# Second feed-forward product by seven block products, softmax maximum and exponential taken from PSUM, and the steady step and tail re-ordered

A Trainium2 kernel in Tile, reviewed for correctness before it was run.

## The reference

~~~python
import numpy as np
import jax
import jax.numpy as jnp
def _softmax(x, axis=-1):
    return jax.nn.softmax(x, axis=axis)
def _gelu(x):
    return jax.nn.gelu(x, approximate=True)
def _silu(x):
    return jax.nn.silu(x)
def _sigmoid(x):
    return jax.nn.sigmoid(x)
def _layernorm(x, axis=-1, eps=1e-05):
    m = jnp.mean(x, axis=axis, keepdims=True)
    v = jnp.var(x, axis=axis, keepdims=True)
    return (x - m) / jnp.sqrt(v + eps)
def _scatter_add(tgt, idx, src, axis=0):
    return tgt.at[idx].add(src)
def _segment_sum(src, seg, n):
    return jax.ops.segment_sum(src, seg, n)
kernel_name = 'mk_xattn_seq_d1_seqx_r4_28c815'
def setup_inputs(seed: int=0):
    np.random.seed(seed)
    _w = jnp.asarray
    def _rec_inputs():
        import jax
        import jax.numpy as jnp
        _rk = jax.random.key(seed)
        x = -0.0002928 + 1 * jax.random.normal(jax.random.fold_in(_rk, 1), (128, 128, 256), jnp.float32)
        _lenS = 128 - jax.random.randint(jax.random.fold_in(_rk, 7), (128,), 0, max(1, 128 // 4) + 1, jnp.int32)
        _lenS2 = 128 - jax.random.randint(jax.random.fold_in(_rk, 8), (128,), 0, max(1, 128 // 4) + 1, jnp.int32)
        _ctx_1024P = jax.random.normal(jax.random.fold_in(_rk, 11), (128, 16, 256), jnp.float32)
        _ctx_1024c = jax.random.dirichlet(jax.random.fold_in(_rk, 511), 0.3 * jnp.ones((16,), jnp.float32), (128, 128))
        _ctx_1024t = jnp.einsum('bsk,bkd->bsd', _ctx_1024c, _ctx_1024P)
        _ctx_1024t = _ctx_1024t * jax.lax.rsqrt(jnp.mean(jnp.square(_ctx_1024t)) + 1e-12) * 0.953939
        ctx_1024 = -1.39393e-06 + 0.999914 * (_ctx_1024t + 0.3 * jax.random.normal(jax.random.fold_in(_rk, 611), (128, 128, 256), jnp.float32))
        return (x, ctx_1024)
    x, ctx_1024 = _rec_inputs()
    def _L0_xattn_setup():
        import jax, jax.numpy as jnp
        import numpy as np
        D_MODEL = 256
        N_HEADS = 16
        D_K = D_MODEL // N_HEADS
        D_FF = 1024
        B, S = (2, 512)
        LN_EPS = 1e-05
        NEG_INF = -1e+30
        def layer_norm(x, g, b):
            mu = jnp.mean(x, axis=-1, keepdims=True)
            var = jnp.mean(jnp.square(x - mu), axis=-1, keepdims=True)
            return (x - mu) * jax.lax.rsqrt(var + LN_EPS) * g + b
        key = jax.random.key(seed)
        ks = jax.random.split(key, 16)
        sd = 0.02
        inp = {'query': jax.random.normal(ks[0], (B, S, D_MODEL), jnp.float32), 'key': jax.random.normal(ks[1], (B, S, D_MODEL), jnp.float32), 'values': jax.random.normal(ks[2], (B, S, D_MODEL), jnp.float32), 'Wq': jax.random.normal(ks[3], (D_MODEL, D_MODEL), jnp.float32) * sd, 'bq': jnp.zeros((D_MODEL,), jnp.float32), 'Wk': jax.random.normal(ks[4], (D_MODEL, D_MODEL), jnp.float32) * sd, 'bk': jnp.zeros((D_MODEL,), jnp.float32), 'Wv': jax.random.normal(ks[5], (D_MODEL, D_MODEL), jnp.float32) * sd, 'bv': jnp.zeros((D_MODEL,), jnp.float32), 'Wo': jax.random.normal(ks[6], (D_MODEL, D_MODEL), jnp.float32) * sd, 'bo': jnp.zeros((D_MODEL,), jnp.float32), 'ln1_g': jnp.ones((D_MODEL,), jnp.float32), 'ln1_b': jnp.zeros((D_MODEL,), jnp.float32), 'W1': jax.random.normal(ks[7], (D_MODEL, D_FF), jnp.float32) * sd, 'b1': jnp.zeros((D_FF,), jnp.float32), 'W2': jax.random.normal(ks[8], (D_FF, D_MODEL), jnp.float32) * sd, 'b2': jnp.zeros((D_MODEL,), jnp.float32), 'ln2_g': jnp.ones((D_MODEL,), jnp.float32), 'ln2_b': jnp.zeros((D_MODEL,), jnp.float32), 'mask': 0}
        return inp
    _L0_xattn_all = _L0_xattn_setup()
    _L0_xattn_in = {k: v for k, v in _L0_xattn_all.items() if k in ('Wq', 'bq', 'Wk', 'bk', 'Wv', 'bv', 'Wo', 'bo', 'ln1_g', 'ln1_b', 'W1', 'b1', 'W2', 'b2', 'ln2_g', 'ln2_b')}
    del _L0_xattn_all
    return {'x': x, 'ctx_1024': ctx_1024, 'L0_xattn_Wq': _L0_xattn_in['Wq'], 'L0_xattn_bq': _L0_xattn_in['bq'], 'L0_xattn_Wk': _L0_xattn_in['Wk'], 'L0_xattn_bk': _L0_xattn_in['bk'], 'L0_xattn_Wv': _L0_xattn_in['Wv'], 'L0_xattn_bv': _L0_xattn_in['bv'], 'L0_xattn_Wo': _L0_xattn_in['Wo'], 'L0_xattn_bo': _L0_xattn_in['bo'], 'L0_xattn_ln1_g': _L0_xattn_in['ln1_g'], 'L0_xattn_ln1_b': _L0_xattn_in['ln1_b'], 'L0_xattn_W1': _L0_xattn_in['W1'], 'L0_xattn_b1': _L0_xattn_in['b1'], 'L0_xattn_W2': _L0_xattn_in['W2'], 'L0_xattn_b2': _L0_xattn_in['b2'], 'L0_xattn_ln2_g': _L0_xattn_in['ln2_g'], 'L0_xattn_ln2_b': _L0_xattn_in['ln2_b']}
def reference(x, ctx_1024, L0_xattn_Wq, L0_xattn_bq, L0_xattn_Wk, L0_xattn_bk, L0_xattn_Wv, L0_xattn_bv, L0_xattn_Wo, L0_xattn_bo, L0_xattn_ln1_g, L0_xattn_ln1_b, L0_xattn_W1, L0_xattn_b1, L0_xattn_W2, L0_xattn_b2, L0_xattn_ln2_g, L0_xattn_ln2_b):
    import jax
    import jax.numpy as jnp
    def _L0_xattn_ref(query, key, values, Wq, bq, Wk, bk, Wv, bv, Wo, bo, ln1_g, ln1_b, W1, b1, W2, b2, ln2_g, ln2_b, mask):
        import jax, jax.numpy as jnp
        import numpy as np
        D_MODEL = 256
        N_HEADS = 16
        D_K = D_MODEL // N_HEADS
        D_FF = 1024
        B, S = (2, 512)
        LN_EPS = 1e-05
        NEG_INF = -1e+30
        def layer_norm(x, g, b):
            mu = jnp.mean(x, axis=-1, keepdims=True)
            var = jnp.mean(jnp.square(x - mu), axis=-1, keepdims=True)
            return (x - mu) * jax.lax.rsqrt(var + LN_EPS) * g + b
        b, s, d = query.shape
        q = (query @ Wq + bq).reshape(b, s, N_HEADS, D_K).transpose(0, 2, 1, 3)
        k = (key @ Wk + bk).reshape(b, s, N_HEADS, D_K).transpose(0, 2, 1, 3)
        v = (values @ Wv + bv).reshape(b, s, N_HEADS, D_K).transpose(0, 2, 1, 3)
        scores = jnp.einsum('bhqd,bhkd->bhqk', q, k) / jnp.sqrt(jnp.float32(D_K))
        i = jnp.arange(s)[:, None]
        j = jnp.arange(s)[None, :]
        allowed = j < i + mask
        scores = jnp.where(allowed, scores, NEG_INF)
        attn = jax.nn.softmax(scores, axis=-1)
        if mask == 0:
            attn = attn.at[:, :, 0, :].set(0.0)
        ctx = jnp.einsum('bhqk,bhkd->bhqd', attn, v)
        ctx = ctx.transpose(0, 2, 1, 3).reshape(b, s, d)
        attn_out = ctx @ Wo + bo
        x = layer_norm(query + attn_out, ln1_g, ln1_b)
        ffn = jax.nn.relu(x @ W1 + b1) @ W2 + b2
        out = layer_norm(x + ffn, ln2_g, ln2_b)
        return out
    x = _L0_xattn_ref(x, ctx_1024, ctx_1024, L0_xattn_Wq, L0_xattn_bq, L0_xattn_Wk, L0_xattn_bk, L0_xattn_Wv, L0_xattn_bv, L0_xattn_Wo, L0_xattn_bo, L0_xattn_ln1_g, L0_xattn_ln1_b, L0_xattn_W1, L0_xattn_b1, L0_xattn_W2, L0_xattn_b2, L0_xattn_ln2_g, L0_xattn_ln2_b, 0)
    return x
_drawn_inputs = setup_inputs
def setup_inputs(seed=0):
    import zlib
    import numpy as np
    out = dict(_drawn_inputs(seed))
    spreads = {'L0_xattn_bq': (0.0, 0.8),
     'L0_xattn_bk': (0.0, 0.8),
     'L0_xattn_bv': (0.0, 0.1),
     'L0_xattn_bo': (0.0, 0.1),
     'L0_xattn_ln1_g': (1.0, 0.2),
     'L0_xattn_ln1_b': (0.0, 0.1),
     'L0_xattn_b1': (0.0, 0.1),
     'L0_xattn_b2': (0.0, 0.1),
     'L0_xattn_ln2_g': (1.0, 0.2),
     'L0_xattn_ln2_b': (0.0, 0.1)}
    factors = {'L0_xattn_Wq': 8.0, 'L0_xattn_Wk': 8.0}
    for name, (base, spread) in spreads.items():
        noise = np.random.default_rng([zlib.crc32(name.encode()), seed]).standard_normal(out[name].shape)
        drawn = base * np.exp(spread * noise) if base else spread * noise
        out[name] = jnp.asarray(drawn.astype(out[name].dtype))
    for name, factor in factors.items():
        out[name] = (out[name] * factor).astype(out[name].dtype)
    return out
~~~

## The kernel before

This version passed the check below.

~~~python
from contextlib import ExitStack
import concourse.bass as bass
import concourse.tile as tile
from concourse import mybir
from concourse.masks import make_identity
from concourse._compat import with_exitstack
F32 = mybir.dt.float32
AF = mybir.ActivationFunctionType
ALU = mybir.AluOpType
AX = mybir.AxisListType
P = 128
NEG_INF = -1e30
LN_EPS = 1e-5
@with_exitstack
def tile_cross_attention_block(
    ctx: ExitStack,
    tc: tile.TileContext,
    x: bass.AP,
    c: bass.AP,
    Wq: bass.AP,
    Wk: bass.AP,
    Wv: bass.AP,
    Wo: bass.AP,
    W1: bass.AP,
    W2: bass.AP,
    bq: bass.AP,
    bk: bass.AP,
    b1: bass.AP,
    bv: bass.AP,
    bo: bass.AP,
    b2: bass.AP,
    ln1_g: bass.AP,
    ln1_b: bass.AP,
    ln2_g: bass.AP,
    ln2_b: bass.AP,
    out: bass.AP,
):
    nc = tc.nc
    B, S, D = x.shape
    assert S == P
    DFF = W1.shape[1]
    H = 16
    DK = D // H
    KC = D // P
    FC = DFF // P
    TP = 2 * P
    NS = P // 32
    HH = H // 2
    NP = B // 2
    HP = P // 2
    QSCALE = 1.0 / DK ** 0.5
    ET = mybir.EngineType
    ctx.enter_context(
        tc.manual_schedule(engines={ET.PE, ET.DVE, ET.Activation, ET.Pool, ET.SP})
    )
    const = ctx.enter_context(tc.tile_pool(name="const", bufs=1))
    loads = ctx.enter_context(tc.tile_pool(name="loads", bufs=3))
    proj = ctx.enter_context(tc.tile_pool(name="proj", bufs=2))
    soft = ctx.enter_context(tc.tile_pool(name="soft", bufs=1))
    ffn = ctx.enter_context(tc.tile_pool(name="ffn", bufs=2))
    small = ctx.enter_context(tc.tile_pool(name="small", bufs=2))
    dram = ctx.enter_context(
        tc.tile_pool(name="dram", bufs=2, space=bass.MemoryType.DRAM)
    )
    psum = ctx.enter_context(tc.tile_pool(name="psum", bufs=1, space=bass.MemoryType.PSUM))
    states = {}
    blocks_of, tokens_of = {}, {}
    def load(ps, both="xc"):
        n = len(ps)
        for which in both:
            src = x if which == "x" else c
            t = loads.tile(
                [P, KC, n * 2 * NS, 32], F32, tag=f"{which}b{n}", name=f"{which}b_{ps[0]}",
                bufs=n,
            )
            blocks = src[2 * ps[0] : 2 * ps[0] + 2 * n].rearrange(
                "b (i t) (k j f) -> j t k (b i) f", t=32, k=KC, f=32
            )
            for j in range(NS):
                nc.sync.dma_start(t[32 * j : 32 * j + 32], blocks[j])
            for u, p in enumerate(ps):
                blocks_of[which, p] = t[:, :, u * 2 * NS : (u + 1) * 2 * NS]
    def load_tokens(g, us=slice(0, 4)):
        if g not in tokens_of:
            tokens_of[g] = loads.tile([P, 4, D], F32, tag="x", name=f"x_{g}", bufs=2)
        nc.sync.dma_start(
            tokens_of[g][:, us], x[4 * g + us.start : 4 * g + us.stop].rearrange("b p d -> p b d")
        )
    def weight(w, name):
        n = w.shape[0] // P
        t = const.tile([P, n, w.shape[1]], F32, tag=name, name=name)
        nc.sync.dma_start(t, w.rearrange("(k p) n -> p k n", p=P))
        return t
    def column(v, name):
        t = const.tile([P, v.shape[1]], F32, tag=name, name=name)
        nc.scalar.dma_start(t, v)
        return t
    def chunks(v, name):
        t = const.tile([P, KC], F32, tag=name, name=name)
        nc.scalar.dma_start(t, v.rearrange("o (k p) -> p (o k)", p=P))
        return t
    def row(v, name):
        t = const.tile([P, v.shape[1]], F32, tag=name, name=name)
        nc.sync.dma_start(t, v.to_broadcast([P, v.shape[1]]))
        return t
    load_tokens(0, slice(0, 2))
    wk = weight(Wk, "wk")
    wq = weight(Wq, "wq")
    c_first = const.tile([P, 4, D], F32, tag="c_first", name="c_first")
    nc.scalar.dma_start(c_first[:, 0:2], c[0:2].rearrange("b p d -> p b d"))
    bk_c = column(bk, "bk_c")
    bq_c = column(bq, "bq_c")
    wv = weight(Wv, "wv")
    load_tokens(0, slice(2, 4))
    nc.sync.dma_start(c_first[:, 2:4], c[2:4].rearrange("b p d -> p b d"))
    power = const.tile([P, 2, 1], F32, tag="power", name="power")
    nc.gpsimd.memset(power, -0.5)
    ident = const.tile([P, P], F32, tag="ident", name="ident")
    make_identity(nc, ident)
    table = const.tile([P, 2, 1], F32, tag="table", name="table")
    nc.scalar.activation(table, power, AF.Exp)
    wo = weight(Wo, "wo")
    bo_r = row(bo, "bo_r")
    bv_c = chunks(bv, "bv_c")
    b1_c = column(b1, "b1_c")
    g1_c = chunks(ln1_g, "g1_c")
    be1_c = chunks(ln1_b, "be1_c")
    load([2, 3])
    w1 = weight(W1, "w1")
    g1_r = row(ln1_g, "g1_r")
    be1_r = row(ln1_b, "be1_r")
    b2_r = row(b2, "b2_r")
    w2 = weight(W2, "w2")
    load_tokens(1)
    load([4, 5])
    g2_r = row(ln2_g, "g2_r")
    be2_r = row(ln2_b, "be2_r")
    be1b_r = const.tile([P, D], F32, tag="be1b_r", name="be1b_r")
    neg = const.tile([P, 2, HP], F32, tag="neg", name="neg")
    nc.gpsimd.memset(neg, 0.0)
    for part in (slice(0, HP), slice(HP, P)):
        nc.gpsimd.affine_select(
            out=neg[part, 1, :], in_=neg[part, 1, :], compare_op=ALU.is_gt, fill=NEG_INF,
            base=0, pattern=[[-1, HP]], channel_multiplier=1,
        )
    one = const.tile([1, P], F32, tag="one", name="one")
    nc.gpsimd.memset(one, 1.0)
    half4 = const.tile([P, 2, NS], F32, tag="half4", name="half4")
    half = const.tile([P, 2], F32, tag="half", name="half")
    nc.gpsimd.memset(half4, 1.0)
    for e in range(2):
        nc.gpsimd.affine_select(
            out=half4[:, e, :], in_=half4[:, e, :], compare_op=ALU.is_ge, fill=0.0,
            base=-DK * e, pattern=[[-32, NS]], channel_multiplier=1,
        )
        nc.gpsimd.affine_select(
            out=half4[:, e, :], in_=half4[:, e, :], compare_op=ALU.is_ge, fill=0.0,
            base=DK * e + DK - 1, pattern=[[32, NS]], channel_multiplier=-1,
        )
    nc.vector.tensor_reduce(half, half4, AX.X, ALU.add)
    vzs, vds = [], []
    for i in range(2):
        vz = const.tile([P, 2, HH, 4, DK], F32, tag=f"vz{i}", name=f"vz{i}")
        nc.gpsimd.memset(vz, 0.0)
        vzs.append(vz)
        vd = const.tile([P, 2, HH, 2, DK], F32, tag=f"vd{i}", name=f"vd{i}")
        nc.gpsimd.memset(vd, 0.0)
        vds.append(vd)
    cxT = const.tile([P, KC, 2, P], F32, tag="cxT", name="cxT")
    nc.gpsimd.memset(cxT, 0.0)
    bov_r = const.tile([P, D], F32, tag="bov_r", name="bov_r")
    turns = [0]
    def at_bank(i, name):
        return psum.tile([P, 512], F32, tag=f"b{i}", name=name)
    def bank(name):
        turns[0] += 1
        return at_bank(4 + turns[0] % 4, name)
    def transposed(src, name):
        pt = bank(name)
        for k in range(KC):
            for s in range(2):
                at = (2 * k + s) * P
                nc.tensor.transpose(
                    pt[:, at : at + P], src[:, s, k * P : (k + 1) * P], ident
                )
        return pt
    def across(dst, src, name, queue):
        n = src.shape[2]
        mid = dram.tile([NS, NS, 32, n], F32, tag=name[: name.index("_")], name=name)
        for i in range(NS):
            queue.dma_start(
                mid[i].rearrange("j b n -> b j n"), src[32 * i : 32 * i + 32]
            )
        queue.dma_start(dst, mid.rearrange("i j b n -> (j b) i n"))
    def tokens(p, which):
        st = states.setdefault(p, {})
        st[which + "T"] = proj.tile([P, KC, TP], F32, tag=which + "T", name=f"{which}T_{p}")
        nc.vector.transpose(
            st[which + "T"], blocks_of.pop((which, p)).rearrange("p k u f -> p k (u f)")
        )
    def add_bo(p):
        st = states[p]
        st["xb"] = proj.tile([P, 2, D], F32, tag="xb", name=f"xb_{p}")
        nc.gpsimd.tensor_tensor(
            st["xb"], tokens_of[p // 2][:, p % 2 * 2 : p % 2 * 2 + 2], bov_r[:, None, :].to_broadcast([P, 2, D]), ALU.add
        )
    def project(w, src, ps):
        for m in range(KC):
            for k in range(KC):
                nc.tensor.matmul(
                    ps[:, m * TP : (m + 1) * TP], w[:, k, m * P : (m + 1) * P], src[:, k, :],
                    start=(k == 0), stop=(k == KC - 1),
                )
        return ps
    def queries(p):
        st = states[p]
        st["qT"] = proj.tile([P, KC, TP], F32, tag="qT", name=f"qT_{p}")
        pq = project(wq, st["xT"], at_bank(4, f"pq_{p}") if p > 3 else bank(f"pq_{p}"))
        for m in range(KC):
            nc.scalar.activation(
                st["qT"][:, m, :], pq[:, m * TP : (m + 1) * TP], AF.Identity,
                bias=bqs_c[:, m : m + 1], scale=QSCALE,
            )
    def keys(p):
        st = states[p]
        st["kT"] = proj.tile([P, KC, 2, TP], F32, tag="kT", name=f"kT_{p}")
        pk = project(wk, st["cT"], at_bank(0, f"pk_{p}") if p > 3 else bank(f"pk_{p}"))
        for m in range(KC):
            for e in range(2):
                nc.scalar.activation(
                    st["kT"][:, m, e, :], pk[:, m * TP : (m + 1) * TP], AF.Identity,
                    bias=bkh[:, m, e : e + 1], scale=half[:, e : e + 1],
                )
    def values(p):
        st = states[p]
        pv = st["pv"] = at_bank(1, f"pv_{p}") if p > 3 else bank(f"pv_{p}")
        for s in range(2):
            for k in range(KC):
                nc.tensor.matmul(
                    pv[:, s * D : (s + 1) * D], st["cT"][:, k, s * P : (s + 1) * P], wv[:, k, :],
                    start=(k == 0), stop=(k == KC - 1),
                )
    def values_out(p):
        st = states[p]
        pv = st.pop("pv")
        st["vz"], st["vd"] = vzs[p % 2], vds[p % 2]
        for s in range(2):
            nc.scalar.copy(
                st["vz"][:, s, :, 0:4:3, :],
                pv[:, s * D : (s + 1) * D].rearrange("p (r e d) -> p r e d", e=2, d=DK),
            )
        for e in range(2):
            nc.scalar.copy(
                st["vd"][e * HP : (e + 1) * HP, :, :, e, :].rearrange("p s r d -> p (s r) d"),
                pv[:HP].rearrange("p (u e d) -> p u e d", e=2, d=DK)[:, :, e, :],
            )
    def wide(name):
        return soft.tile([P, NS * (H + HH) * 32], F32, tag="wide", name=name, bufs=4)
    def room(p, hi):
        st = states[p]
        if "sm" not in st:
            st["sm"] = wide(f"sm_{p}")
        at = H * P if not hi else 0
        n = P if hi else HP
        st["sm", hi] = st["sm"][:, at : at + H * n].rearrange("p (h j) -> p h j", j=n)
        st["nmx", hi] = small.tile([P, H], F32, tag=f"nmx{hi}", name=f"nmx{hi}_{p}")
    def scores(p, hi):
        st = states[p]
        n = P if hi else HP
        sps = [at_bank(r, f"pss{hi}_{p}_{r}") for r in range(NS)]
        for m in range(KC):
            for s in range(2):
                first = s * P
                for r in range(NS):
                    strip = slice(32 * r, 32 * r + 32)
                    nc.tensor.matmul(
                        sps[r][
                            s * HP : (s + 1) * HP, m * 2 * n : (m + 1) * 2 * n
                        ].rearrange("p (e j) -> p e j", e=2),
                        st["qT"][strip, m, first + hi * HP : first + hi * HP + HP],
                        st["kT"][strip, m, :, first : first + n],
                        start=True, stop=True,
                    )
        st["sps", hi] = sps
        room(p, hi)
    def scores_both(p):
        st = states[p]
        for hi in range(2):
            st["sps", hi] = [
                at_bank(r if hi else (6, 7, 4, 5)[r], f"pss{hi}_{p}_{r}") for r in range(NS)
            ]
            room(p, hi)
        one, two = (0, 1), (2, 3)
        for strips, hi, m in (
            (two, 0, 0), (one, 1, 0), (two, 0, 1), (one, 1, 1),
            (two, 1, 0), (two, 1, 1), (one, 0, 0), (one, 0, 1),
        ):
            n = P if hi else HP
            for s in range(2):
                for r in strips:
                    strip, first = slice(32 * r, 32 * r + 32), s * P
                    nc.tensor.matmul(
                        st["sps", hi][r][
                            s * HP : (s + 1) * HP, m * 2 * n : (m + 1) * 2 * n
                        ].rearrange("p (e j) -> p e j", e=2),
                        st["qT"][strip, m, first + hi * HP : first + hi * HP + HP],
                        st["kT"][strip, m, :, first : first + n],
                        start=True, stop=True,
                    )
    def mask(p, hi, rs):
        st = states[p]
        n = P if hi else HP
        no = neg.rearrange("p u j -> p (u j)") if hi else neg[:, 1, :]
        for r in rs:
            nc.vector.tensor_tensor(
                st["sm", hi][:, 4 * r : 4 * r + 4, :],
                st["sps", hi][r][:, : 4 * n].rearrange("p (n j) -> p n j", j=n),
                no[:, None, :].to_broadcast([P, 4, n]),
                ALU.add,
            )
    def maximum(p, hi, part):
        st = states[p]
        n = P if hi else HP
        sm, nmx = st["sm", hi], st["nmx", hi]
        nc.vector.tensor_reduce(nmx[:, part], sm[:, part, :], AX.X, ALU.max, negate=True)
        nc.gpsimd.tensor_tensor(
            sm[:, part, :], sm[:, part, :],
            nmx[:, part, None].to_broadcast([P, part.stop - part.start, n]), ALU.add,
        )
    def exponential(p, hi, part):
        sm = states[p]["sm", hi]
        nc.scalar.activation(sm[:, part, :], sm[:, part, :], AF.Exp)
    ALL, ONE, TWO = slice(0, H), slice(0, HH), slice(HH, H)
    def sums(p, hi, part):
        st = states[p]
        sm = st["sm", hi]
        n = sm.shape[2]
        su = small.tile([P, H], F32, tag=f"su{hi}", name=f"su{hi}_{p}_{part.start}")
        rs = small.tile([P, H], F32, tag=f"rs{hi}", name=f"rs{hi}_{p}_{part.start}")
        su, rs = su[:, part], rs[:, part]
        nc.vector.tensor_reduce(su, sm[:, part, :], AX.X, ALU.add)
        nc.vector.reciprocal(rs, su)
        nc.gpsimd.tensor_tensor(
            sm[:, part, :], sm[:, part, :],
            rs[:, :, None].to_broadcast([P, part.stop - part.start, n]), ALU.mult,
        )
    def turn(p, hi, t):
        st = states[p]
        if "tb" not in st:
            st["tb"] = wide(f"tb_{p}").rearrange("p (j n) -> p j n", j=NS)
        at = (t if hi else 2) * 256
        nc.vector.transpose(
            st["tb"][:, :, at : at + 256].rearrange("p j (n a) -> p n j a", a=32),
            st["sm", hi].rearrange("p h j -> p (h j)")[:, t * 1024 : (t + 1) * 1024].rearrange(
                "p (n j a) -> p n j a", j=NS, a=32
            ),
        )
    def bring(p, queue, which):
        st = states[p]
        if "pT" not in st:
            pT = st["pT whole"] = wide(f"pT_{p}").rearrange("p (i n) -> p i n", i=NS)
            st["pT"] = pT.rearrange("p i (n a) -> p i n a", a=32)
        for u in which:
            i, j = u // NS, u % NS
            queue.dma_start(
                st["pT whole"][32 * j : 32 * j + 32, i, :], st["tb"][32 * i : 32 * i + 32, j, :]
            )
    def turn_on_pe(p, hi, ts):
        st = states[p]
        sm = st["sm", hi].rearrange("p h j -> p (h j)")
        if "pT" not in st:
            pT = wide(f"pT_{p}").rearrange("p (i n) -> p i n", i=NS)
            st["pT"] = pT.rearrange("p i (n a) -> p i n a", a=32)
        for t in ts:
            pt = bank(f"ptp{hi}_{p}_{t}")
            for i in range(4):
                at = (4 * t + i) * P
                nc.tensor.transpose(pt[:, i * P : (i + 1) * P], sm[:, at : at + P], ident)
            n = 4 * t if hi else H + 4 * t
            nc.scalar.copy(
                st["pT"][:, :, n : n + 4, :].rearrange("p i n a -> p n i a"),
                pt.rearrange("p (n i a) -> p n i a", i=NS, a=32),
            )
    def weigh(p):
        st = states[p]
        pT = st.pop("pT")
        pc = at_bank(7, f"pc_{p}") if p > 1 else bank(f"pc_{p}")
        for m in range(KC):
            for s in range(2):
                at = (m * 2 + s) * P
                for j in range(NS):
                    nc.tensor.matmul(
                        pc[32 * j : 32 * j + 32, at : at + HP],
                        st["vd"][:, s, 4 * m + j].rearrange("p e d -> p (e d)"),
                        pT[:, 2 * s : 2 * s + 2, H + 2 * j + m, :],
                        start=True, stop=True,
                    )
            for s in range(2):
                at = (m * 2 + s) * P
                for e in range(2):
                    for j in range(NS):
                        nc.tensor.matmul(
                            pc[32 * j : 32 * j + 32, at + HP : at + P],
                            st["vz"][:, s, 4 * m + j, 2 * e : 2 * e + 2, :].rearrange(
                                "p e d -> p (e d)"
                            ),
                            pT[:, 2 * s : 2 * s + 2, 4 * j + 2 * m + e, :],
                            start=(e == 0), stop=(e == 1),
                        )
        st["pc"] = pc
    def context(p):
        pc = states[p].pop("pc").rearrange("p (u i) -> p u i", i=P)
        nc.scalar.copy(cxT.rearrange("p m s i -> p (m s) i")[:, :, 1:], pc[:, :, 1:])
    def attention_out(p):
        st = states[p]
        po = st["po"] = at_bank(5, f"po_{p}") if p > 1 else bank(f"po_{p}")
        for s in range(2):
            for k in range(KC):
                nc.tensor.matmul(
                    po[:, s * D : (s + 1) * D], cxT[:, k, s, :], wo[:, k, :],
                    start=(k == 0), stop=(k == KC - 1),
                )
    def stats(p, t, i):
        st = states[p]
        mv = st["mv", i] = small.tile([P, 2, 2], F32, tag=f"mv{i}", name=f"mv{i}_{p}")
        for s in range(2):
            bs = small.tile([P, 6], F32, tag="bs", name=f"bs{i}_{p}_{s}", bufs=4)
            nc.vector.bn_stats(bs, t[:, s])
            nc.vector.bn_aggr(mv[:, s], bs)
    def deviation(p, i):
        st = states[p]
        ve = small.tile([P, 2, 1], F32, tag=f"ve{i}", name=f"ve{i}_{p}")
        sd = st["sd", i] = small.tile([P, 2, 1], F32, tag=f"sd{i}", name=f"sd{i}_{p}")
        nc.gpsimd.tensor_scalar(ve, st["mv", i][:, :, 1:2], LN_EPS, None, ALU.add)
        nc.gpsimd.tensor_tensor(sd, ve, power, ALU.pow)
    def attention_sum(p):
        st = states[p]
        t1 = st["t1"] = ffn.tile([P, 2, D], F32, tag="t1", name=f"t1_{p}")
        nc.vector.tensor_tensor(
            t1, st.pop("po").rearrange("p (s d) -> p s d", s=2), st.pop("xb"), ALU.add
        )
    def attention_stats(p):
        stats(p, states[p]["t1"], 1)
        deviation(p, 1)
    def norm1(p):
        st = states[p]
        x1 = st["x1"] = ffn.tile([P, 2, D], F32, tag="x1", name=f"x1_{p}")
        t1, mv, sd = st.pop("t1"), st.pop(("mv", 1)), st.pop(("sd", 1))
        for s in range(2):
            if p != 1:
                nc.scalar.activation(
                    x1[:, s], t1[:, s], AF.Identity, bias=st["nb", 1][:, s], scale=sd[:, s]
                )
                continue
            nc.vector.tensor_scalar(
                x1[:, s], t1[:, s], mv[:, s, 0:1], sd[:, s], ALU.subtract, ALU.mult
            )
    def residual1(p):
        st = states[p]
        x1b = st["x1b"] = ffn.tile([P, 2, D], F32, tag="x1b", name=f"x1b_{p}", bufs=3)
        nc.gpsimd.tensor_tensor(
            x1b, st["x1"], g1_r[:, None, :].to_broadcast([P, 2, D]), ALU.mult
        )
        nc.gpsimd.tensor_tensor(
            x1b, x1b, be1b_r[:, None, :].to_broadcast([P, 2, D]), ALU.add
        )
    def shift(p, i):
        st = states[p]
        nb = st["nb", i] = small.tile([P, 2, 1], F32, tag=f"nb{i}", name=f"nb{i}_{p}")
        for s in range(2):
            nc.gpsimd.tensor_scalar(
                nb[:, s], st["mv", i][:, s, 0:1], st["sd", i][:, s], -1.0, ALU.mult, ALU.mult
            )
    def scale_and_shift(p):
        st = states[p]
        deviation(p, 2)
        shift(p, 2)
    def norm2(p):
        st = states[p]
        t2, sd, nb = st["t2"], st["sd", 2], st["nb", 2]
        for s in range(2):
            nc.scalar.activation(
                t2[:, s], t2[:, s], AF.Identity, bias=nb[:, s], scale=sd[:, s]
            )
    def finish(p):
        t2 = states[p]["t2"]
        nc.gpsimd.tensor_tensor(t2, t2, g2_r[:, None, :].to_broadcast([P, 2, D]), ALU.mult)
        nc.gpsimd.tensor_tensor(t2, t2, be2_r[:, None, :].to_broadcast([P, 2, D]), ALU.add)
    def norm_alone(t2, mean, sd):
        nc.vector.scalar_tensor_tensor(t2, t2, mean, g2_r, ALU.subtract, ALU.mult)
        nc.vector.scalar_tensor_tensor(t2, t2, sd, be2_r, ALU.mult, ALU.add)
    def store(p):
        nc.sync.dma_start(
            out[2 * p : 2 * p + 2].rearrange("b p d -> p b d"), states.pop(p)["t2"]
        )
    b1e_c = const.tile([P, FC], F32, tag="b1e_c", name="b1e_c")
    b1s = const.tile([P, DFF // NS], F32, tag="b1s", name="b1s")
    def fold_norm1():
        ps = bank("ps_b1")
        n = DFF // NS
        for k in range(KC):
            for j in range(NS):
                nc.tensor.matmul(
                    ps[32 * j : 32 * j + 1, :n].rearrange("o (p u) -> o p u", p=P),
                    be1_c[:, k : k + 1],
                    w1[:, k, j * n : (j + 1) * n].rearrange("d (u p) -> d p u", p=P),
                    start=(k == 0), stop=(k == KC - 1),
                )
        for j in range(NS):
            at = slice(32 * j, 32 * j + 1)
            nc.scalar.copy(b1s[at], ps[at, :n])
    def add_b1():
        for j in range(NS):
            nc.sync.dma_start(
                b1e_c[:, 2 * j : 2 * j + 2],
                b1s[32 * j : 32 * j + 1].rearrange("o (p u) -> o p u", p=P),
            )
    def scale_w1():
        for k in range(KC):
            nc.scalar.activation(
                w1[:, k, :], w1[:, k, :], AF.Identity, bias=0.0, scale=g1_c[:, k : k + 1]
            )
    def fold_values():
        ps = bank("ps_bv")
        for k in range(KC):
            nc.tensor.matmul(
                ps[:, :D], bvw[:, k, :], wo[:, k, :], start=(k == 0), stop=False
            )
        nc.tensor.matmul(ps[:, :D], one, bo_r[0:1], start=False, stop=True)
        return ps
    def add_values(ps):
        nc.scalar.copy(bov_r, ps[:, :D])
    def turn_x1(p, queue=nc.sync):
        st = states[p]
        tb = ffn.tile([P, NS, 4 * 32], F32, tag="tbx", name=f"tbx_{p}")
        nc.vector.transpose(
            tb.rearrange("p j (u a) -> p u j a", a=32),
            st["x1"].rearrange("p s (k j a) -> p (s k) j a", k=KC, a=32),
        )
        x1T = ffn.tile([P, NS, 4 * 32], F32, tag="x1T", name=f"x1T_{p}")
        across(x1T, tb, f"x1t_{p}", queue)
        st["x1T"] = x1T.rearrange("p i (s k a) -> p s i k a", s=2, k=KC)
    def turn_x1_on_pe(p):
        st = states[p]
        x1T = ffn.tile([P, NS, 4 * 32], F32, tag="x1T", name=f"x1T_{p}")
        st["x1T"] = x1T.rearrange("p i (s k a) -> p s i k a", s=2, k=KC)
        pt = transposed(st["x1"], f"ptn_{p}").rearrange(
            "p (k s i a) -> p k s i a", k=KC, s=2, i=NS
        )
        for k in range(KC):
            if p == 0:
                nc.scalar.activation(
                    st["x1T"][:, :, :, k, :], pt[:, k], AF.Identity,
                    bias=be1_c[:, k : k + 1], scale=g1_c[:, k : k + 1],
                )
            else:
                nc.scalar.copy(st["x1T"][:, :, :, k, :], pt[:, k])
    def hidden(p, fs, between=None):
        st = states[p]
        if fs[0] == 0:
            st["hT"] = ffn.tile([P, FC, TP], F32, tag="hT", name=f"hT_{p}", bufs=1)
        for f in fs[::2]:
            if p == 0:
                ph = bank(f"ph_{p}_{f}")
            else:
                ph = at_bank((2, 3, 4, 0)[f // 2], f"ph_{p}_{f}")
            for i in range(2):
                for k in range(KC):
                    nc.tensor.matmul(
                        ph[:, i * TP : (i + 1) * TP].rearrange("p (s i a) -> p s i a", s=2, a=32),
                        w1[:, k, (f + i) * P : (f + i + 1) * P], st["x1T"][:, :, :, k, :],
                        start=(k == 0), stop=(k == KC - 1),
                    )
            for i in range(2):
                nc.scalar.activation(
                    st["hT"][:, f + i, :], ph[:, i * TP : (i + 1) * TP], AF.Relu,
                    bias=(b1e_c if p else b1_c)[:, f + i : f + i + 1], scale=1.0,
                )
            if between:
                between(f)
    def second(p, s, fs=range(FC), pad=0):
        st = states[p]
        if s == 0 and fs[0] == 0:
            st["py"] = at_bank(6, f"py_{p}")
        for f in fs:
            nc.tensor.matmul(
                st["py"][:, s * D : (s + 1) * D], st["hT"][:, f, s * P : (s + 1) * P],
                w2[:, f, :], start=(f == 0), stop=(f == FC - 1),
            )
            for _ in range(pad):
                nc.tensor.nop(hint="pad", nofuse=True)
    def second_sum(p):
        st = states[p]
        t2 = st["t2"] = ffn.tile([P, 2, D], F32, tag="t2", name=f"t2_{p}")
        nc.vector.tensor_tensor(
            t2, st.pop("py").rearrange("p (s d) -> p s d", s=2), st.pop("x1b"), ALU.add
        )
    warm = bank("warm")
    for i in range(12):
        nc.tensor.transpose(warm[:, i % 4 * P : (i % 4 + 1) * P], ident, ident)
    states[0] = {}
    for which, first in (("c", c_first[:, 0:2]), ("x", tokens_of[0][:, 0:2])):
        st = states[0]
        st[which + "T"] = proj.tile([P, KC, TP], F32, tag=which + "T", name=f"{which}T_0")
        pt = transposed(first, f"pt{which}_0")
        nc.vector.tensor_copy(st[which + "T"].rearrange("p k i -> p (k i)"), pt)
    bkh = const.tile([P, KC, 2], F32, tag="bkh", name="bkh")
    for m in range(KC):
        nc.vector.tensor_scalar(bkh[:, m, :], half, bk_c[:, m : m + 1], None, ALU.mult)
    bqs_c = const.tile([P, KC], F32, tag="bqs_c", name="bqs_c")
    nc.vector.tensor_scalar(bqs_c, bq_c, QSCALE, None, ALU.mult)
    bvw = const.tile([P, KC, P], F32, tag="bvw", name="bvw")
    nc.vector.memset(bvw[:, :, 0:1], 0.0)
    nc.vector.tensor_copy(bvw[:, :, 1:], bv_c[:, :, None].to_broadcast([P, KC, P - 1]))
    st["kT"] = proj.tile([P, KC, 2, TP], F32, tag="kT", name="kT_0")
    for m in range(KC):
        pk = bank(f"pk_0_{m}")
        for k in range(KC):
            nc.tensor.matmul(
                pk[:, :TP], wk[:, k, m * P : (m + 1) * P], st["cT"][:, k, :],
                start=(k == 0), stop=(k == KC - 1),
            )
        for e in range(2):
            if m == 0:
                nc.scalar.activation(
                    st["kT"][:, m, e, :], pk[:, :TP], AF.Identity,
                    bias=bkh[:, m, e : e + 1], scale=half[:, e : e + 1],
                )
            else:
                nc.vector.tensor_scalar(
                    st["kT"][:, m, e, :], pk[:, :TP], half[:, e : e + 1],
                    bkh[:, m, e : e + 1], ALU.mult, ALU.add,
                )
    st["qT"] = proj.tile([P, KC, TP], F32, tag="qT", name="qT_0")
    for m in range(KC):
        pq = bank(f"pq_0_{m}")
        for k in range(KC):
            nc.tensor.matmul(
                pq[:, :TP], wq[:, k, m * P : (m + 1) * P], st["xT"][:, k, :],
                start=(k == 0), stop=(k == KC - 1),
            )
        if m == 0:
            nc.scalar.activation(
                st["qT"][:, m, :], pq[:, :TP], AF.Identity,
                bias=bqs_c[:, m : m + 1], scale=QSCALE,
            )
        else:
            nc.vector.tensor_scalar(
                st["qT"][:, m, :], pq[:, :TP], QSCALE, bqs_c[:, m : m + 1],
                ALU.mult, ALU.add,
            )
    A, B = (0, 1), (2, 3)
    scores(0, 1)
    states[1] = {}
    for which, first in (("x", tokens_of[0][:, 2:4]), ("c", c_first[:, 2:4])):
        st = states[1]
        st[which + "T"] = proj.tile([P, KC, TP], F32, tag=which + "T", name=f"{which}T_1")
        pt = transposed(first, f"pt{which}_1")
        nc.scalar.copy(st[which + "T"].rearrange("p k i -> p (k i)"), pt)
    values(0)
    values_out(0)
    mask(0, 1, A)
    maximum(0, 1, ONE)
    mask(0, 1, B)
    maximum(0, 1, TWO)
    exponential(0, 1, ONE)
    queries(1)
    scores(0, 0)
    mask(0, 0, A)
    mask(0, 0, B)
    maximum(0, 0, ALL)
    exponential(0, 1, TWO)
    sums(0, 1, ONE)
    keys(1)
    sums(0, 1, TWO)
    exponential(0, 0, ALL)
    values(1)
    ps_bv = fold_values()
    sums(0, 0, ALL)
    scores(1, 1)
    mask(1, 1, A)
    maximum(1, 1, ONE)
    turn_on_pe(0, 1, range(2))
    add_values(ps_bv)
    values_out(1)
    turn_on_pe(0, 1, range(2, 4))
    mask(1, 1, B)
    maximum(1, 1, TWO)
    add_bo(0)
    turn_on_pe(0, 0, range(2))
    tokens(2, "x")
    scores(1, 0)
    exponential(1, 1, ONE)
    weigh(0)
    context(0)
    mask(1, 0, A)
    mask(1, 0, B)
    maximum(1, 0, ALL)
    tokens(2, "c")
    exponential(1, 1, TWO)
    queries(2)
    attention_out(0)
    sums(1, 1, ONE)
    attention_sum(0)
    attention_stats(0)
    shift(0, 1)
    exponential(1, 0, ALL)
    sums(1, 1, TWO)
    keys(2)
    norm1(0)
    sums(1, 0, ALL)
    nc.gpsimd.tensor_tensor(be1b_r, be1_r, b2_r, ALU.add)
    values(2)
    values_out(2)
    def load_ahead(p):
        if p % 2 == 0 and p + 4 < NP:
            load([p + 4, p + 5], "x")
        if p % 2 == 1:
            if p + 3 < NP:
                load([p + 3, p + 4], "c")
            if 3 < p < NP - 1:
                load_tokens((p + 1) // 2)
    def low_scores(p):
        scores(p, 0)
        mask(p, 0, A)
        mask(p, 0, B)
        maximum(p, 0, ALL)
    EVERY = range(NS * NS)
    def third():
        p = 2
        scores(p, 1)
        mask(p, 1, A)
        maximum(p, 1, ONE)
        turn_x1_on_pe(0)
        turn_on_pe(1, 1, range(2))
        fold_norm1()
        add_b1()
        hidden(0, range(FC // 4))
        mask(p, 1, B)
        maximum(p, 1, TWO)
        exponential(p, 1, ONE)
        low_scores(p)
        hidden(0, range(FC // 4, FC // 2))
        turn_on_pe(1, 1, range(2, 4))
        turn_on_pe(1, 0, range(2))
        hidden(0, range(FC // 2, 3 * FC // 4))
        tokens(3, "x")
        add_bo(1)
        sums(p, 1, ONE)
        exponential(p, 1, TWO)
        tokens(3, "c")
        load_ahead(2)
        load_tokens(2)
        exponential(p, 0, ALL)
        sums(p, 1, TWO)
        weigh(p - 1)
        context(p - 1)
        queries(p + 1)
        sums(p, 0, ALL)
        add_bo(2)
        turn(p, 1, 0)
        turn(p, 1, 1)
        attention_out(p - 1)
        attention_sum(p - 1)
        turn(p, 0, 0)
        bring(p, nc.sync, EVERY[:8])
        attention_stats(p - 1)
        tokens(p + 2, "x")
        tokens(p + 2, "c")
        keys(p + 1)
        norm1(p - 1)
        turn_x1(p - 1)
        values(p + 1)
        values_out(p + 1)
        add_bo(p + 1)
        residual1(0)
        residual1(p - 1)
        hidden(0, range(3 * FC // 4, FC), lambda f: bring(p, nc.scalar, EVERY[8:]))
    LATE_FIRST = (*EVERY[8:], *EVERY[:8])
    def fourth():
        p = 3
        load_ahead(p)
        scores(p, 1)
        mask(p, 1, A)
        maximum(p, 1, ONE)
        second(0, 0)
        mask(p, 1, B)
        maximum(p, 1, TWO)
        exponential(p, 1, ONE)
        second(0, 1)
        tokens(p + 2, "c")
        sums(p, 1, ONE)
        exponential(p, 1, TWO)
        second_sum(0)
        sums(p, 1, TWO)
        weigh(p - 1)
        context(p - 1)
        scores(p, 0)
        scale_w1()
        nc.gpsimd.tensor_tensor(b1e_c, b1e_c, b1_c, ALU.add)
        queries(p + 1)
        mask(p, 0, A)
        mask(p, 0, B)
        maximum(p, 0, ALL)
        exponential(p, 0, ALL)
        turn(p, 1, 0)
        turn(p, 1, 1)
        attention_out(p - 1)
        attention_sum(p - 1)
        attention_stats(p - 1)
        shift(p - 1, 1)
        sums(p, 0, ALL)
        tokens(p + 2, "x")
        keys(p + 1)
        hidden(1, range(FC), lambda f: norm1(p - 1) if f == 2 else None)
        turn_x1(p - 1)
        turn(p, 0, 0)
        bring(p, nc.sync, LATE_FIRST)
        stats(0, states[0]["t2"], 2)
        scale_and_shift(0)
        norm2(0)
    def fifth():
        p = 4
        load_ahead(p)
        scores_both(p)
        mask(p, 0, B)
        mask(p, 1, A)
        maximum(p, 1, ONE)
        queries(p + 1)
        mask(p, 1, B)
        maximum(p, 1, TWO)
        exponential(p, 1, ONE)
        mask(p, 0, A)
        maximum(p, 0, ALL)
        keys(p + 1)
        exponential(p, 1, TWO)
        values(p)
        values_out(p)
        sums(p, 1, ONE)
        exponential(p, 0, ALL)
        sums(p, 1, TWO)
        sums(p, 0, ALL)
        tokens(p + 2, "x")
        tokens(p + 2, "c")
        second(1, 0)
        second(1, 1)
        turn(p, 1, 0)
        turn(p, 1, 1)
        turn(p, 0, 0)
        bring(p, nc.sync, LATE_FIRST)
        hidden(2, range(FC // 2))
    def step(p):
        last = p == NP - 1
        weigh(p - 2)
        context(p - 2)
        scores_both(p)
        second_sum(p - 4)
        residual1(p - 3)
        finish(p - 5)
        store(p - 5)
        add_bo(p - 1)
        load_ahead(p)
        mask(p, 0, B)
        mask(p, 1, A)
        maximum(p, 1, ONE)
        if not last:
            queries(p + 1)
        attention_out(p - 2)
        mask(p, 1, B)
        maximum(p, 1, TWO)
        exponential(p, 1, ONE)
        mask(p, 0, A)
        attention_sum(p - 2)
        attention_stats(p - 2)
        shift(p - 2, 1)
        maximum(p, 0, ALL)
        if not last:
            keys(p + 1)
        exponential(p, 1, TWO)
        values(p)
        stats(p - 4, states[p - 4]["t2"], 2)
        scale_and_shift(p - 4)
        values_out(p)
        sums(p, 1, ONE)
        exponential(p, 0, ALL)
        sums(p, 1, TWO)
        def between(f):
            if f == (FC // 2 if p == 5 else 2):
                norm1(p - 2)
        hidden(p - 3, range(FC // 2 if p == 5 else 0, FC), between)
        turn_x1(p - 2)
        norm2(p - 4)
        sums(p, 0, ALL)
        if p + 2 < NP:
            tokens(p + 2, "x")
            tokens(p + 2, "c")
        turn(p, 1, 0)
        turn(p, 1, 1)
        turn(p, 0, 0)
        bring(p, nc.sync, LATE_FIRST)
        pad = 7 if p in (28, 51) else 0
        second(p - 3, 0, pad=pad)
        second(p - 3, 1, pad=pad)
    third()
    fourth()
    fifth()
    for p in range(5, NP):
        step(p)
    p = NP - 1
    weigh(p - 1)
    context(p - 1)
    second_sum(p - 3)
    residual1(p - 2)
    finish(p - 4)
    add_bo(p)
    hidden(p - 2, range(2))
    attention_out(p - 1)
    attention_sum(p - 1)
    attention_stats(p - 1)
    shift(p - 1, 1)
    stats(p - 3, states[p - 3]["t2"], 2)
    scale_and_shift(p - 3)
    store(p - 4)
    hidden(p - 2, range(2, FC), lambda f: norm1(p - 1) if f == 4 else None)
    turn_x1(p - 1)
    norm2(p - 3)
    second(p - 2, 0)
    second(p - 2, 1)
    weigh(p)
    context(p)
    second_sum(p - 2)
    residual1(p - 1)
    finish(p - 3)
    hidden(p - 1, range(2))
    attention_out(p)
    attention_sum(p)
    attention_stats(p)
    shift(p, 1)
    stats(p - 2, states[p - 2]["t2"], 2)
    scale_and_shift(p - 2)
    store(p - 3)
    hidden(p - 1, range(2, FC), lambda f: norm1(p) if f == 4 else None)
    turn_x1(p)
    norm2(p - 2)
    residual1(p)
    finish(p - 2)
    second(p - 1, 0)
    second(p - 1, 1)
    store(p - 2)
    second_sum(p - 1)
    hidden(p, range(FC))
    stats(p - 1, states[p - 1]["t2"], 2)
    deviation(p - 1, 2)
    for s in range(2):
        norm_alone(states[p - 1]["t2"][:, s], states[p - 1]["mv", 2][:, s, 0:1], states[p - 1]["sd", 2][:, s])
    store(p - 1)
    st = states[NP - 1]
    t2 = ffn.tile([P, 2, D], F32, tag="t2", name="t2_last")
    for s in range(2):
        py = at_bank(6 + s, f"py_last_{s}")
        for f in range(FC):
            nc.tensor.matmul(
                py[:, :D], st["hT"][:, f, s * P : (s + 1) * P], w2[:, f, :],
                start=(f == 0), stop=(f == FC - 1),
            )
        nc.vector.tensor_tensor(t2[:, s], py[:, :D], st["x1b"][:, s], ALU.add)
        bs = small.tile([P, 6], F32, tag="bs", name=f"bs_last_{s}", bufs=4)
        mv = small.tile([P, 2], F32, tag="mvl", name=f"mv_last_{s}")
        nc.vector.bn_stats(bs, t2[:, s])
        nc.vector.bn_aggr(mv, bs)
        sd = small.tile([P, 1], F32, tag="sdl", name=f"sd_last_{s}")
        nc.vector.tensor_scalar(sd, mv[:, 1:2], LN_EPS, None, ALU.add)
        nc.gpsimd.tensor_tensor(sd, sd, power[:, 0], ALU.pow)
        norm_alone(t2[:, s], mv[:, 0:1], sd)
        nc.sync.dma_start(out[2 * NP - 2 + s], t2[:, s])
_PLAIN = ["x", "ctx_1024", "L0_xattn_Wq", "L0_xattn_Wk", "L0_xattn_Wv", "L0_xattn_Wo", "L0_xattn_W1", "L0_xattn_W2"]
_COLUMNS = ["L0_xattn_bq", "L0_xattn_bk", "L0_xattn_b1"]
_ROWS = ["L0_xattn_bv", "L0_xattn_bo", "L0_xattn_b2", "L0_xattn_ln1_g", "L0_xattn_ln1_b", "L0_xattn_ln2_g", "L0_xattn_ln2_b"]
_OUTS = [((128, 128, 256), "float32")]
def kernel(**inputs):
    import numpy as _np
    import concourse.bacc as _bacc
    import concourse.tile as _tile
    from concourse import mybir as _mybir
    from concourse.bass_utils import run_bass_kernel_spmd as _run
    nc = _bacc.Bacc("TRN2", target_bir_lowering=False, num_devices=1)
    arrays, args = {}, []
    for name in _PLAIN + _COLUMNS + _ROWS:
        a = _np.asarray(inputs[name])
        if name in _COLUMNS:
            a = a.reshape(-1, P).T
        elif name in _ROWS:
            a = a.reshape(1, -1)
        a = _np.ascontiguousarray(a)
        arrays[f"in_{name}_dram"] = a
        args.append(nc.dram_tensor(f"in_{name}_dram", a.shape, _mybir.dt.from_np(a.dtype), kind="ExternalInput").ap())
    for i, (shape, dtype) in enumerate(_OUTS):
        dt = _mybir.dt.from_np(_np.dtype(dtype))
        args.append(nc.dram_tensor(f"out_{i}_dram", shape, dt, kind="ExternalOutput").ap())
    with _tile.TileContext(nc) as tc:
        tile_cross_attention_block(tc, *args)
    r = _run(nc, [arrays], core_ids=[0])
    got = tuple(r.results[0][f"out_{i}_dram"] for i in range(len(_OUTS)))
    return got[0]
~~~

## The change

The second feed-forward matmul is recast as a 2x2 block product with seven multiplications instead of eight. The weight combinations are made once in `wt`, the hidden combinations are made per pair in `hS`, and the results are recombined on the Vector engine. For the high half of the scores, the mask is added in place in PSUM on the masked columns only, the maximum is read from PSUM, and each head's exponential takes its negated maximum as bias, which removes a GpSimd pass. The steady step and the tail are re-ordered so that the second product runs one step later and fills the Tensor engine's gaps.

~~~diff
--- before.py
+++ after.py
@@ -594,8 +594,95 @@
         t2 = st["t2"] = ffn.tile([P, 2, D], F32, tag="t2", name=f"t2_{p}")
         nc.vector.tensor_tensor(
             t2, st.pop("py").rearrange("p (s d) -> p s d", s=2), st.pop("x1b"), ALU.add
         )
+    def mask_high(p, rs):
+        st = states[p]
+        for r in rs:
+            ps = st["sps", 1][r].rearrange("p (n j) -> p n j", j=P)
+            nc.vector.tensor_tensor(
+                ps[:, :, HP:], ps[:, :, HP:], neg[:, 1, None, :].to_broadcast([P, 4, HP]), ALU.add
+            )
+        for r in rs:
+            nc.vector.tensor_reduce(
+                st["nmx", 1][:, 4 * r : 4 * r + 4],
+                st["sps", 1][r].rearrange("p (n j) -> p n j", j=P), AX.X, ALU.max, negate=True,
+            )
+    def low_maximum(p):
+        st = states[p]
+        nc.vector.tensor_reduce(st["nmx", 0], st["sm", 0], AX.X, ALU.max, negate=True)
+    def exponential_by_head(p, hi, heads):
+        st = states[p]
+        sm, nmx = st["sm", hi], st["nmx", hi]
+        for h in heads:
+            src = st["sps", 1][h // 4][:, h % 4 * P : h % 4 * P + P] if hi else sm[:, h, :]
+            nc.scalar.activation(sm[:, h, :], src, AF.Exp, bias=nmx[:, h : h + 1], scale=1.0)
+    wt = const.tile([P, 4, FC // 2, P], F32, tag="wt", name="wt")
+    def combine_w2():
+        w = w2.rearrange("p (k e) (h d) -> p e h k d", e=2, h=2)
+        nc.gpsimd.tensor_tensor(wt[:, 0], w[:, 0, 1], w[:, 0, 0], ALU.subtract)
+        nc.gpsimd.tensor_tensor(wt[:, 1], w[:, 1, 1], wt[:, 0], ALU.subtract)
+        nc.gpsimd.tensor_tensor(wt[:, 2], w[:, 1, 1], w[:, 0, 1], ALU.subtract)
+        nc.gpsimd.tensor_tensor(wt[:, 3], w[:, 1, 0], wt[:, 1], ALU.subtract)
+    def combine_hidden(p, engines):
+        st = states[p]
+        h = st["hT"].rearrange("p (k e) (s t) -> p e s k t", e=2, s=2)
+        hs = st["hS"] = ffn.tile([P, 4, FC // 2, P], F32, tag="hS", name=f"hS_{p}", bufs=1)
+        one, two = engines
+        one.tensor_tensor(hs[:, 0], h[:, 0, 1], h[:, 1, 1], ALU.add)
+        two.tensor_tensor(hs[:, 2], h[:, 0, 0], h[:, 0, 1], ALU.subtract)
+        one.tensor_tensor(hs[:, 1], hs[:, 0], h[:, 0, 0], ALU.subtract)
+        two.tensor_tensor(hs[:, 3], h[:, 1, 0], hs[:, 1], ALU.subtract)
+    def second_by_seven(p):
+        st = states[p]
+        hT, hs = st["hT"], st["hS"]
+        py = st["py"] = at_bank(6, f"py_{p}")
+        pz = st["pz"] = at_bank(7, f"pz_{p}")
+        def product(out, left, right):
+            for k in range(FC // 2):
+                nc.tensor.matmul(
+                    out, left(k), right(k), start=(k == 0), stop=(k == FC // 2 - 1)
+                )
+        def raw(e, s):
+            return lambda k: hT[:, 2 * k + e, s * P : (s + 1) * P]
+        def weights(e, h):
+            return lambda k: w2[:, 2 * k + e, h * P : (h + 1) * P]
+        product(py[:, :P], raw(0, 0), weights(0, 0))
+        product(pz[:, :P], raw(1, 0), weights(1, 0))
+        product(pz[:, 2 * P : 3 * P], raw(1, 1), lambda k: wt[:, 3, k])
+        product(py[:, 3 * P :], lambda k: hs[:, 0, k], lambda k: wt[:, 0, k])
+        product(py[:, 2 * P : 3 * P], lambda k: hs[:, 2, k], lambda k: wt[:, 2, k])
+        product(py[:, P : 2 * P], lambda k: hs[:, 1, k], lambda k: wt[:, 1, k])
+        product(pz[:, P : 2 * P], lambda k: hs[:, 3, k], weights(1, 1))
+    def sum_of_seven(p):
+        st = states[p]
+        t2 = st["t2"] = ffn.tile([P, 2, D], F32, tag="t2", name=f"t2_{p}")
+        t = t2.rearrange("p s (h d) -> p (s h) d", h=2)
+        py, pz = st.pop("py"), st.pop("pz")
+        x1b = st.pop("x1b").rearrange("p s (h d) -> p (s h) d", h=2)
+        def add(to, of, at):
+            n = to.shape[1]
+            nc.vector.tensor_tensor(
+                to, of, py[:, None, at * P : (at + 1) * P].to_broadcast([P, n, P]), ALU.add
+            )
+        add(t, x1b, 0)
+        add(t[:, 1:], t[:, 1:], 1)
+        add(t[:, 2:], t[:, 2:], 2)
+        add(t[:, 1::2], t[:, 1::2], 3)
+        nc.vector.tensor_tensor(
+            t[:, :3], t[:, :3], pz[:, : 3 * P].rearrange("p (n d) -> p n d", d=P), ALU.add
+        )
+    def second_half(p, s):
+        st = states[p]
+        py = at_bank(6, f"py_{p}_{s}")
+        for f in range(FC):
+            nc.tensor.matmul(
+                py[:, :D], st["hT"][:, f, s * P : (s + 1) * P], w2[:, f, :],
+                start=(f == 0), stop=(f == FC - 1),
+            )
+        if s == 0:
+            st["t2"] = ffn.tile([P, 2, D], F32, tag="t2", name=f"t2_{p}")
+        nc.vector.tensor_tensor(st["t2"][:, s], py[:, :D], st["x1b"][:, s], ALU.add)
     warm = bank("warm")
     for i in range(12):
         nc.tensor.transpose(warm[:, i % 4 * P : (i % 4 + 1) * P], ident, ident)
     states[0] = {}
@@ -843,112 +930,111 @@
         tokens(p + 2, "x")
         tokens(p + 2, "c")
         second(1, 0)
         second(1, 1)
+        combine_w2()
         turn(p, 1, 0)
         turn(p, 1, 1)
         turn(p, 0, 0)
         bring(p, nc.sync, LATE_FIRST)
         hidden(2, range(FC // 2))
+    ONES, TWOS = range(HH), range(HH, H)
+    POOL_ALONE = (nc.gpsimd, nc.gpsimd)
     def step(p):
         last = p == NP - 1
         weigh(p - 2)
         context(p - 2)
         scores_both(p)
-        second_sum(p - 4)
-        residual1(p - 3)
-        finish(p - 5)
-        store(p - 5)
+        if p > 6:
+            combine_hidden(p - 4, POOL_ALONE)
+        if p == 5:
+            second_sum(1)
+            finish(0)
+            store(0)
         add_bo(p - 1)
         load_ahead(p)
         mask(p, 0, B)
-        mask(p, 1, A)
-        maximum(p, 1, ONE)
+        mask_high(p, A)
+        exponential_by_head(p, 1, ONES)
+        mask_high(p, B)
+        exponential_by_head(p, 1, TWOS)
+        mask(p, 0, A)
+        low_maximum(p)
+        if p > 5:
+            norm2(p - 5)
         if not last:
             queries(p + 1)
+        exponential_by_head(p, 0, range(H))
         attention_out(p - 2)
-        mask(p, 1, B)
-        maximum(p, 1, TWO)
-        exponential(p, 1, ONE)
-        mask(p, 0, A)
         attention_sum(p - 2)
         attention_stats(p - 2)
         shift(p - 2, 1)
-        maximum(p, 0, ALL)
         if not last:
             keys(p + 1)
-        exponential(p, 1, TWO)
         values(p)
-        stats(p - 4, states[p - 4]["t2"], 2)
-        scale_and_shift(p - 4)
         values_out(p)
         sums(p, 1, ONE)
-        exponential(p, 0, ALL)
         sums(p, 1, TWO)
-        def between(f):
-            if f == (FC // 2 if p == 5 else 2):
-                norm1(p - 2)
-        hidden(p - 3, range(FC // 2 if p == 5 else 0, FC), between)
-        turn_x1(p - 2)
-        norm2(p - 4)
         sums(p, 0, ALL)
+        residual1(p - 3)
+        if p > 6:
+            second_by_seven(p - 4)
+        elif p == 6:
+            second_half(2, 1)
+        norm1(p - 2)
+        hidden(p - 3, range(FC // 2 if p == 5 else 0, FC))
+        if p == 5:
+            second_half(2, 0)
         if p + 2 < NP:
             tokens(p + 2, "x")
             tokens(p + 2, "c")
+        turn_x1(p - 2)
         turn(p, 1, 0)
         turn(p, 1, 1)
         turn(p, 0, 0)
         bring(p, nc.sync, LATE_FIRST)
-        pad = 7 if p in (28, 51) else 0
-        second(p - 3, 0, pad=pad)
-        second(p - 3, 1, pad=pad)
+        if p > 5:
+            finish(p - 5)
+            store(p - 5)
+        if p > 6:
+            sum_of_seven(p - 4)
+        stats(p - 4, states[p - 4]["t2"], 2)
+        scale_and_shift(p - 4)
     third()
     fourth()
     fifth()
     for p in range(5, NP):
         step(p)
+    BOTH = (nc.vector, nc.gpsimd)
+    def behind(p):
+        weigh(p)
+        context(p)
+        combine_hidden(p - 2, BOTH)
+        norm2(p - 3)
+        second_by_seven(p - 2)
+        attention_out(p)
+        attention_sum(p)
+        attention_stats(p)
+        shift(p, 1)
+        residual1(p - 1)
+        finish(p - 3)
+        store(p - 3)
+        sum_of_seven(p - 2)
+        stats(p - 2, states[p - 2]["t2"], 2)
+        scale_and_shift(p - 2)
+        hidden(p - 1, range(FC), lambda f: norm1(p) if f == 0 else None)
+        turn_x1(p)
     p = NP - 1
-    weigh(p - 1)
-    context(p - 1)
-    second_sum(p - 3)
-    residual1(p - 2)
-    finish(p - 4)
     add_bo(p)
-    hidden(p - 2, range(2))
-    attention_out(p - 1)
-    attention_sum(p - 1)
-    attention_stats(p - 1)
-    shift(p - 1, 1)
-    stats(p - 3, states[p - 3]["t2"], 2)
-    scale_and_shift(p - 3)
-    store(p - 4)
-    hidden(p - 2, range(2, FC), lambda f: norm1(p - 1) if f == 4 else None)
-    turn_x1(p - 1)
-    norm2(p - 3)
-    second(p - 2, 0)
-    second(p - 2, 1)
-    weigh(p)
-    context(p)
-    second_sum(p - 2)
-    residual1(p - 1)
-    finish(p - 3)
-    hidden(p - 1, range(2))
-    attention_out(p)
-    attention_sum(p)
-    attention_stats(p)
-    shift(p, 1)
-    stats(p - 2, states[p - 2]["t2"], 2)
-    scale_and_shift(p - 2)
-    store(p - 3)
-    hidden(p - 1, range(2, FC), lambda f: norm1(p) if f == 4 else None)
-    turn_x1(p)
+    behind(p - 1)
+    behind(p)
+    combine_hidden(p - 1, BOTH)
     norm2(p - 2)
+    second_by_seven(p - 1)
     residual1(p)
     finish(p - 2)
-    second(p - 1, 0)
-    second(p - 1, 1)
     store(p - 2)
-    second_sum(p - 1)
+    sum_of_seven(p - 1)
     hidden(p, range(FC))
     stats(p - 1, states[p - 1]["t2"], 2)
     deviation(p - 1, 2)
     for s in range(2):
~~~

## The check

The check is the build for the chip, then a run in the instruction-level simulator with its race detector on. The run must end, and the outputs must be finite and agree with the reference within bounds. The ways it can end:

A. it passes
B. a data race: two accesses to the same memory (SBUF, PSUM or DRAM) that nothing orders, a PSUM bank conflict among them
C. a semaphore race: a wait that different increments can meet, or an increment or clear that is not ordered with a wait and can change what the wait sees
D. deadlock or hang: instructions wait on each other for ever, whether the build finds the cycle, the simulator stops, or the run times out
E. NaN or inf turns up in an output or on the way
F. wrong values: finite, but they differ from the reference by more than the check allows
G. a read of memory that was never written or still holds another tile's data, or an access out of bounds
H. the build refuses the kernel: no space, an operand or instruction that the hardware rules do not allow, or a check of the builder such as low-precision accumulation
I. the chip stops the program with an error

## The review, before the run

**Algebra of the seven products.** This is the riskiest part.
- With A[s,e] the hidden blocks and B[e,h] the weight blocks, `hs` holds S1=A10+A11, S2=S1-A00, S3=A00-A10 and S4=A01-S2.
- `wt` holds T1=B01-B00, T2=B11-T1, T3=B11-B01, and B10-T2, which is minus the usual T4.
- `py` columns hold A00·B00, S2·T2, S3·T3 and S1·T1. `pz` columns hold A01·B10, S4·B11 and A11·(B10-T2).
- In `sum_of_seven`, block 0 receives P1+P2 and block 1 receives P1+P6+P5+P3. Block 2 receives P1+P6+P7-P4 and block 3 receives P1+P6+P7+P5. All four are correct, and `pz[:, 3P:]` is never read.
- fp32 values of order one lose little to the extra additions.

**PSUM groups.** Each `product` finishes its accumulation before the next one starts in the same bank. A later `start` therefore clears only the bits of closed groups and leaves their data.

**Banks 6 and 7.**
- In step p, `pc` (7) is read by `context`, then `scores_both` writes 6 and 7, and `mask(p, 0, A)` reads them.
- `second_by_seven` then writes both, and `sum_of_seven` at the end of the step reads both before the next `weigh`.
- The only first write ahead of an older tile's last read is step 5: `scores_both(5)` reaches bank 6 before `second_sum(1)`. That is PE waiting on a DVE instruction that needs nothing from those scores, and the old version had the same pattern.

**Banks 0 to 5.** `queries` (4) follows `mask(p, 0, B)`. `keys` (0) and `values` (1) follow the Act reads in `exponential_by_head`. `hidden` uses 2, 3, 4 and 0 after their Act readers.

**In-place PSUM mask.** `mask_high` has one PSUM input, one SBUF input and an fp32 output. Act's read of a head needs `nmx[:, h : h + 1]`, which that bank's reduce writes. DVE and Act therefore do not meet in one bank.

**Softmax values.** The first half of `neg` is zero, so masking only `HP:` is equivalent. Row 0 of the low half gives -1e30 + 1e30 = 0 and exp = 1. The sum is finite and `context` drops that column.

**Single and few buffers.**
- `hT` (1): `combine_hidden(p-4)` and `second_by_seven(p-4)` come before `hidden(p-3)`. In step 6, `second_half(2, 1)` comes before `hidden(3)`.
- `hS` (1): it is rewritten one step after its PE readers.
- `t2` (2): t2_2 needs `store(0)`, which is earlier in step 5. t2_3 in step 7 needs `store(1)` from step 6. After that, t2_{p-4} needs the store in step p-1.
- `x1b` (3): x1b_{p-3} reuses x1b_{p-6}, which was summed in step p-2. x1b_5 reuses x1b_2, which is last read in step 6.
- `x1` (2): x1_{p-2} follows `residual1(p-4)`.
- `wide` (4): the first writes keep their order.

**Warm-up and tail.** Pair 1 uses `second_sum`, pair 2 uses two `second_half` calls, and pairs 3 to 62 use seven products. After step 63, `behind(62)` handles product 60 and hidden 61, and `behind(63)` handles product 61 and hidden 62. The final lines then do product 62 and pair 63. Stores run 58, 59, 60, 61, 62 and last, each once.

**SBUF space.** In bytes per partition: const about 63.4K, loads 24.6K, proj 24.6K, soft 49.2K, ffn 43.0K, small 1.5K. The total is about 206.2K (201.4 KiB). The Trainium skill's SBUF page gives about 208 KiB usable on trn2, so the added 16 KiB fits with little to spare.

**Operand forms.** `t[:, 1::2]` and `neg[:, 1, None, :]` are new spellings of step and None indexing that the old code already used (`0:4:3`, `[:, part, None]`). All the new operands start at partition 0, and GpSimd touches only SBUF.

The SBUF total deserves the least trust, followed by the slot order in steps 5 to 7. Both close on paper.

Chances: A 88%, B 2%, C 1%, D 3%, E 0.5%, F 2%, G 1%, H 2%, I 0.5%.

Forecast: A.

## The result

The version passed the check. It also gave the right result on a Trainium2 chip.

## An earlier try

An earlier version of this change deadlocked:

~~~text
DeadlockException: Deadlock detected!
Tile t2_2_1594 (needed by I-1595, InstTensorTensor from kernel.py::684) is waiting for a slot of tag 't2' of pool 'ffn' (bufs=2); all of that tag's slots are held by t2_0_973, t2_1_1446.
Tile pss0_6_0_1697 (needed by I-1732, InstMatmult from kernel.py::302) is waiting for a slot of tag 'b6' of pool 'psum' (bufs=1); all of that tag's slots are held by py_2_0_1585.
If the tiles on a line above must be live at the same time, raise bufs= for their tag or give some of them another tag.
  line 1083, in kernel: with _tile.TileContext(nc) as tc:
~~~

From that version to this one:

~~~diff
--- before.py
+++ after.py
@@ -948,6 +948,8 @@
             combine_hidden(p - 4, POOL_ALONE)
         if p == 5:
             second_sum(1)
+            finish(0)
+            store(0)
         add_bo(p - 1)
         load_ahead(p)
         mask(p, 0, B)
@@ -990,8 +992,9 @@
         turn(p, 1, 1)
         turn(p, 0, 0)
         bring(p, nc.sync, LATE_FIRST)
-        finish(p - 5)
-        store(p - 5)
+        if p > 5:
+            finish(p - 5)
+            store(p - 5)
         if p > 6:
             sum_of_seven(p - 4)
         stats(p - 4, states[p - 4]["t2"], 2)
~~~

## Why

**The `t2` slots in trip p = 5.** This is the one place where a run decides. Tag `t2` has two slots.
- In code order, `second_sum(0)` in `fourth` writes `t2_0` first, and `second_sum(1)` in step 5 then writes `t2_1`. Later in step 5, `second_half(2, 0)` first writes `t2_2` with a Vector add.
- `t2_0` is read last by `store(0)`, so `t2_2` waits for that store.
- This version runs `finish(0)` and `store(0)` directly after `second_sum(1)`, ahead of `second_half(2, 0)`. Their input `norm2(0)` is already in `fourth`.

**The earlier try.** It differs only in keeping `finish(0)` and `store(0)` after `bring(p, nc.sync, LATE_FIRST)`, and the build reported a deadlock.
- The message names `t2_2_1594` as the waiter and `t2_0_973` and `t2_1_1446` as the holders.
- Read from the code, the cycle runs as follows. The Vector add for `t2_2` waits for `store(0)` on SP. On SP, that store follows the DMAs of `turn_x1` and `bring`. Those DMAs need Vector transposes that come after the add. This assumes that the engines listed in `manual_schedule` keep code order. The message names slots and not queues.
- The second line of the message is a consequence. `py_2_0` is written in step 5, and its reader is the stuck add. `scores_both(6)` comes next in code order, and its `pss0_6_0` waits for the same bank `b6`.

**Later `t2` slots.** `t2_3` is written in step 7 by `sum_of_seven(3)`, after `store(1)` in step 6. From there each `t2_{p-4}` follows `store(p-6)` of the step before. The guard `if p > 5:` keeps pair 0 from being stored twice. Without it, `finish(0)` would look up `states[0]` after `store(0)` had popped it and meet a missing key (not run).

**Bank 6 on entry to step 5.** `py_1` is written in `fifth`, and `scores_both(5)` comes next for that bank. `second_sum(1)`, which reads `py_1`, follows in code. The Tensor engine waits for a Vector add that, besides the finished `py_1`, needs `x1b_1` and the second `t2` slot. Both are available and nothing in the add needs those scores, so there is no cycle.

**Banks 6 and 7 in the steady step.** `context`, the low masks and `sum_of_seven` each read their tiles before the next writer in code order. Each of the seven products closes its group before another starts in that bank, so the clearing of status bits by a later `start` loses no sum.

**The seven products.** `wt` and `hS` give P1 = A00·B00, P2 = A01·B10, P3 = S4·B11, A11·(B10−T2), P5 = S1·T1, P6 = S2·T2 and P7 = S3·T3. The slices `t[:, 1:]`, `t[:, 2:]`, `t[:, 1::2]` and `t[:, :3]` put them in the right blocks. Because `wt[:, 3]` is B10−T2, the last addition takes a plus sign. With T2−B10 there, block 2 would be wrong (not run).

**The mask and maximum in PSUM.** `nmx[:, h : h + 1]` comes from the reduce of that head's bank, so the Scalar engine reads the bank only after the Vector engine has masked and reduced it. The first half of `neg` is zero, so masking only `HP:` matches the old mask.

**What is not settled.** No run leaves out one of the other orderings. For those, the pass shows that the whole works, and the reasons are read from the code. The SBUF total is known only to fit. The exact margin is not shown.

## On a chip

The check counts a PSUM bank conflict as a data race. The Trainium skill's "PSUM — Partial Sum Buffer" page says that on a chip the Vector and Scalar engines meeting in one bank and quadrant raises an error and can return wrong data. Here the version passed the check and also gave the right result on a Trainium2 chip. How many chip runs were made, and at what speed, is not shown.

## The review in hindsight

The forecast was right. The deciding step was the slot count over the irregular trips: "t2_2 needs `store(0)`, which is earlier in step 5." The earlier try shows that this placement separates a deadlock from a pass. The check of the block algebra, down to the sign carried by `wt[:, 3]`, was equally necessary for ruling out wrong values.

There is one real weakness. The review noted that `store(0)` comes earlier, but it did not say why the position matters. It did not trace the SP queue from the store back through `bring` and `turn_x1` to the Vector transposes. That trace shows how a later `store(0)` closes a cycle. The review ranked the slot order of steps 5 to 7 second, behind the SBUF total.

## What to carry to other kernels

When work is moved between steps of a kernel with a fixed engine order, list for each tag the instruction that releases the oldest slot, and check that neither it nor anything it waits for, queue order included, waits for the new first write. A release by a DMA also waits until the earlier DMAs of its queue have been issued, and so for whatever feeds them. Count the warm-up trips separately from the steady state, because the one failure shown here was in the first trip of the loop.
